# A change to a kernel

A Trainium2 kernel in raw Bass. Each change is traced through the code before it is run; then its result is given, and at the end why.

## The inputs

From the reference program:

~~~python
kernel_name = 'mk_adj_resnorm_d4_adj_64_10cda7'
~~~

The reference program's inputs, by name, type and shape:

~~~text
x: float32 [4096, 64]
adj: float32 [4096, 4096]
L0_gnn_weight: float32 [4, 64, 64]
L1_gnn_W_gat: float32 [64, 64]
L1_gnn_a_gat: float32 [128, 1]
L1_gnn_w_ih_e: float32 [192, 128]
L1_gnn_w_hh_e: float32 [192, 64]
L1_gnn_b_ih_e: float32 [192]
L1_gnn_b_hh_e: float32 [192]
L1_gnn_w_ih_n: float32 [192, 64]
L1_gnn_w_hh_n: float32 [192, 64]
L1_gnn_b_ih_n: float32 [192]
L1_gnn_b_hh_n: float32 [192]
L2_gnn_weight: float32 [64, 64]
L2_gnn_bias: float32 [64]
L3_gnn_weight: float32 [64, 64]
L3_gnn_bias: float32 [64]
~~~

## The kernel

This version passes the check below. Parts that the changes do not touch are left out, as marked.

~~~python
from contextlib import ExitStack
import numpy as np
import concourse.bass as bass
from concourse import mybir
ALU = mybir.AluOpType
ACT = mybir.ActivationFunctionType
AX_X = mybir.AxisListType.X
F32 = mybir.dt.float32
BF16 = mybir.dt.bfloat16
I16 = mybir.dt.int16
U8 = mybir.dt.uint8
P = 128
N = 4096
F = 64
NB = N // P
QC = 1024
NQ = N // QC
GB = 4
NS = NB // GB
HALF = 512
CB = QC // P
RING = 4
SLOTS = NQ * NS
# ... lines 24 to 38 left out
def adjacency_stack(nc, adjT, x, xT, cheb_w, gatWT, gat_a2, wieT, wheT, bie, bhe, winT, whnT, bin_, bhn,
                    w2, b2, w3, b3, out):
    adj_slots = adjT.rearrange("(g k p) (q c) -> p g k q c", k=GB, p=P, c=QC)
    codes_dram = nc.dram_tensor("codes", [SLOTS, 2, P, GB * HALF], U8, kind="Internal").ap()
    ctx = ExitStack()
    with ctx:
# ... lines 45 to 48 left out
        ps = ctx.enter_context(nc.psum_tensor("ps", [P, 8, HALF], F32))
        WORK = 26 * 1024
        ring = sb("ring", [P, RING, GB, QC])
        X = sb("X", [P, NB, F])
        Y = sb("Y", [P, NB, F])
        room_f = sb("room_f", [P, CB, F])
        stage_words = sb("stage_words", [P, 2 * GB * P])
        turn_in = sb("turn_in", [P, QC])
        diag = sb("diag", [P, NB])
        degrees = sb("degrees", [P, NB, 2])
        edge_sum = sb("edge_sum", [P, NB])
        stats = sb("stats", [P, 10, NB])
# ... lines 61 to 85 left out
        fold = sb("fold", [P, F])
        at = [0]
        def carve(words, reset=None):
            if reset is not None:
                at[0] = reset
            a = at[0]
            at[0] += words
            assert at[0] <= WORK, at[0]
            return work[:, a:a + words]
        T1 = carve(NB * F, 0).rearrange("p (b f) -> p b f", f=F)
        T2_words = carve(NB * F)
# ... lines 97 to 99 left out
        sets = [carve(2 * GB * QC // 2) for _ in range(2)]
        present, signs = (w.bitcast(BF16).rearrange("p (t k c) -> p t k c", t=2, k=GB) for w in sets)
        mask, later = (w[:, 0:GB * HALF].bitcast(BF16).rearrange("p (t k c) -> p t k c", t=2, k=GB) for w in sets)
        xT_parts = [w[0:F, GB * HALF:2 * GB * HALF] for w in sets]
        codes = carve(2 * GB * HALF // 4).bitcast(U8).rearrange("p (t k c) -> p t k c", t=2, k=GB)
        row_sum = carve(NQ * QC).rearrange("p (q c) -> p q c", c=QC)
        count_in = carve(QC)
        spare = work[:, WORK - 2 * GB * QC:WORK].rearrange("p (r k c) -> p r k c", r=2, k=GB)
        assert at[0] <= WORK - 2 * GB * QC
        more_words = carve(2 * 2 * QC // 2, 0)
        less_words = carve(2 * 2 * QC // 2)
        negs_words = carve(2 * 2 * QC)
        more, less = (w.bitcast(BF16).rearrange("p (t k c) -> p t k c", t=2, k=2) for w in (more_words, less_words))
        negs = negs_words.rearrange("p (t k c) -> p t k c", t=2, k=2)
        parts2 = carve(NB * 3 * F // 2).bitcast(BF16).rearrange("p (b n) -> p b n", n=3 * F)
        hid = carve(CB * 8 * F).rearrange("p (c g n) -> p c g n", c=CB, g=2)
        parts = carve(NB * 3 * F // 2).bitcast(BF16).rearrange("p (b n) -> p b n", n=3 * F)
        weighted_in = carve(QC)
        hT = carve(QC)[0:F + 1, :]
        h2T = carve(HALF)
        own = carve(GB * P).rearrange("p (k c) -> p k c", k=GB)
        shares = carve(CB * P).rearrange("p (c n f) -> p c n f", c=CB, n=2)
        small = carve(16 * 2 * CB).rearrange("p (i c n) -> p i c n", i=16, c=CB)
        gate_words = carve(CB * 2 * F)
# ... lines 124 to 132 left out
        fold_hi = carve(4 * HALF, 0).rearrange("p (i c) -> p i c", c=HALF)
        aggT = carve(N // 2)
        angles = carve(3 * QC).rearrange("p (u c) -> p u c", u=3)
        fold_odd = carve(8 * HALF).rearrange("p (i c) -> p i c", c=HALF)
        assert at[0] == 11 * QC
        U = carve(NB * U_COLS).rearrange("p (b f) -> p b f", f=U_COLS)
        U_E, U_POS, U_NEG, U_B, U_A = range(F, F + 5)
        dist_region = carve(N)
        UT = dist_region[0:ROWS, :]
        signs_w = dist_region[MOVE:MOVE + 3, 0:N // 2].bitcast(BF16)
        signs_m = dist_region[MOVE:MOVE + 3, N // 2:N].bitcast(BF16)
        VT = carve(N)[0:ROWS, :]
        logs = [stage_words[:], carve(QC), turn_in[:]]
# ... lines 146 to 152 stand in the diff
        def strip(quad):
            return ring[:, 2 + quad % 2].rearrange("p k (t c) -> p (k t) c", c=HALF)
        def strip_part(quad, t):
            return ring[:, 2 + quad % 2].rearrange("p k (i t c) -> p t (k i) c", i=2, t=2)[:, t]
        def own_blocks(slot, s):
            first = slot[:, 0, s * GB * P:(s * GB + 1) * P]
            return bass.AP(first.tensor, first.offset, [first.ap[0], (QC + P, GB), (1, P)])
# ... lines 160 to 172 left out
        units, off_units, own_units = [], [], []
        for five in range(UNITS // 5):
            for kind in "OODOD" if five < UNITS // 5 - 1 else "OOODD":
                left, stream = (off_left, off_units) if kind == "O" else (own_left, own_units)
                u = Unit(len(units), *left.pop(0))
                u.place = len(stream)
                stream.append(u)
                units.append(u)
# ... lines 181 to 184 left out
        ends = [u for u in units if u.last]
        for stream in (off_units, own_units):
            done = 0
            for u in stream:
                u.kept_before = done
                if u.last:
                    done = ends.index(u) + 1
        for u in units:
            u.sums = 4 if u.off else 5
            u.edges = ring[:, 0, u.place % 4, :] if u.off else ring[:, 1, u.place % 2, :]
        for u in off_units:
            u.offs = u.place
            u.quad = u.place // GB
            u.cols = slice(u.place % GB * P, (u.place % GB + 1) * P)
# ... lines 199 to 206 stand in the diff
        n = 0
        for quad, end in enumerate(quad_ends):
            n = max(n, end + 3, MOVED_AT[-1] + 2)
# ... lines 210 to 216 stand in the diff
            products_end.append(n - 1)
        def unit_at(n):
            return units[n] if 0 <= n < UNITS else None
        def off_at(n):
            u = unit_at(n)
            return u if u and u.off else None
        PAIRS = 2 * NS
        L2_TILES = [(Q, s) for part in ((0, 1, 2, 3), (4, 5), (6, 7)) for Q in (0, 1) for s in part]
        L2_TILES += [(Q, s) for Q in (2, 3) for s in range(NS)]
# ... lines 226 to 232 stand in the diff
        def dve_decays(i):
            return max(i - ACT_ONLY, 0)
        block = ctx.enter_context(nc.Block())
        loaded = [sem(f"loaded{r}") for r in range(RING)]
        consts_in = sem("consts_in")
# ... lines 238 to 305 left out
        sum2_copied = sem("sum2_copied")
        sum2_turned = sem("sum2_turned")
        sum2_read = sem("sum2_read")
# ... lines 309 to 317 left out
        dist_ready = sem("dist_ready")
        raised = sem("raised")
# ... lines 320 to 360 left out
        class Tile:
            def __init__(self, t):
                self.t = t
                self.p, rest = divmod(t, SLOTS)
# ... lines 365 to 373 left out
                self.ranked = self.t if self.p == 0 else self.t - SLOTS if self.p == 2 else None
# ... lines 375 to 377 left out
        tiles = [Tile(t) for t in range(3 * SLOTS)]
# ... lines 379 to 381 left out
        for a in tiles:
            want = (a.q, a.g)
            if a.t % SLOTS == 0:
# ... lines 385 to 392 left out
            else:
                a.slot = held.index(want)
# ... lines 395 to 397 left out
            a.room = ring[:, a.slot] if a.slot < RING else spare[:, a.slot - RING]
# ... lines 399 to 406 left out
        def _(sp):
            def wait_for_last_use(t):
                sp.wait_ge(tile_multiplied, t + 1)
                sp.wait_ge(tile_masked, t + 1)
                if t >= SLOTS:
                    sp.wait_ge(tile_signed, min(t + 1 - SLOTS, SLOTS))
            for a in tiles:
# ... lines 414 to 417 left out
                sp.dma_start(a.room, adj_slots[:, a.g:a.g + 1, :, a.q:a.q + 1, :].rearrange(
# ... lines 419 to 431 left out
            for u in range(2):
                sp.wait_ge(codes_stored[u], SLOTS * 16)
            sp.wait_ge(pair_used, 2 + 2 * SLOTS)
            for i, (Q, s) in enumerate(L2_TILES):
# ... lines 436 to 441 left out
                src = codes_dram[Q * NS + s:Q * NS + s + 1].rearrange("a h p n -> p (a h) n")
# ... lines 443 to 453 left out
            def load_strip(quad):
                J, I = units[quad_ends[quad]].J, units[quad_ends[quad]].I
                for t in range(2):
                    first = t * HALF + quad % 2 * 2 * P
                    src = adj_slots[:, I * 2:(I + 1) * 2, :, J:J + 1, first:first + 2 * P].rearrange(
                        "p g k b c -> p (g k) (b c)")
                    sp.dma_start(strip_part(quad, t), src).then_inc(strip_in[quad % 2], 16)
            sp.wait_ge(pair_used, 2 + 2 * (SLOTS - RING + 2))
# ... lines 462 to 465 left out
            for r in (2, 3):
                sp.wait_ge(pair_used, 2 + 2 * (SLOTS - RING + r + 1))
                load_strip(r - 2)
            turns = [(own_units[i - 2].n + 1, 0, i) for i in range(2, len(own_units))]
            turns += [(off_units[i - 3].n + 1, 1, i) for i in range(4, len(off_units), 2)]
            turns += [(quad_ends[q - 2] + 1, 2, q) for q in range(2, len(quad_ends))]
            for done, kind, i in sorted(turns):
# ... lines 473 to 482 left out
        def _(pool):
# ... lines 484 to 497 left out
            step(nc.gpsimd.memset(fold[:], 0.0))
            diagonal(fold[:], 0, 1.0, F)
            diagonal(fold[:], -F, 1.0, F)
# ... lines 501 to 517 left out
            for i in range(SLOTS):
# ... lines 519 to 523 left out
            def copy_last_signs(h):
                cols = slice(3 * QC + h * HALF, 3 * QC + (h + 1) * HALF)
                pool.wait_ge(ut_copied, 4 + h)
                nc.gpsimd.tensor_scalar(signs_w[:, cols], UT[F:F + 3, cols], -FAR / DIST_SCALE, None,
                                        ALU.mult).then_inc(last_signs_copied, 1)
                pool.wait_ge(vt_tail_copied, 4 + h)
                pool.wait_ge(last_signs_copied, 2 * h + 1)
                nc.gpsimd.tensor_copy(signs_m[:, cols], VT[F:F + 3, cols]).then_inc(last_signs_copied, 1)
                pool.wait_ge(last_signs_copied, 2 * h + 2)
            for u in units:
                pool.wait_ge(g_made, u.n + 1)
                if u.off:
                    pool.wait_ge(edges_in[0][u.place // 2 % 2], (u.place // 4 + 1) * 16)
# ... lines 537 to 545 stand in the diff
                if n == 0:
                    pe.wait_ge(weights_made, 1)
                if n >= 2:
                    pe.wait_ge(first_read, n - 1)
                pe.wait_ge(xT_in[n // 2], 16)
                for c in range(8):
                    b = n * 8 + c
                    part = xT_parts[n // 2][:, b % (NB // 2) * P:(b % (NB // 2) + 1) * P]
# ... lines 554 to 573 left out
            def count(a):
                u = a.t % 2
                pe.wait_ge(tile_masked, a.t + 1)
                pe.wait_ge(tile_signed, a.t - SLOTS + 1)
                if a.own:
                    pe.wait_ge(diag_masked, 2 * (2 * (a.turn - NQ) + a.g % 2 + 1))
                if a.s == 0:
                    if a.turn == NQ:
                        pe.wait_ge(codes_made, 2 * SLOTS)
                    else:
                        pe.wait_ge(counts_copied, a.turn - NQ)
                for k in (0, 2):
                    st, sp_ = a.s == 0 and k == 0, a.s == NS - 1 and k == 2
                    for h in range(2):
                        cols = slice(h * HALF, (h + 1) * HALF)
# ... lines 589 to 593 left out
            def turn(n):
                last = tiles[n * NS]
                pe.wait_ge(product_copied, 2 * (n + 1))
                for c in range(CB):
                    mm = nc.tensor.matmul(ps[:, last.banks + c // 4, (c % 4) * P:(c % 4 + 1) * P],
                                          turn_in[:, c * P:(c + 1) * P], turn_w[:, last.p, :], start=True, stop=True)
# ... lines 600 to 612 left out
            for a in tiles:
# ... lines 614 to 623 left out
                for pair in range(2):
                    for h in range(2):
                        start, stop = a.s == 0 and pair == 0, a.s == NS - 1 and pair == 1
                        cols = slice(h * HALF, (h + 1) * HALF)
                        for i in range(2):
                            k = 2 * pair + i
                            mm = nc.tensor.matmul(ps[i * F:(i + 1) * F, a.banks + h, :], rows_of(a, k),
                                                  a.room[:, k, cols], start=start, stop=stop)
# ... lines 632 to 634 left out
                if a.t == 2 * SLOTS:
# ... lines 636 to 646 left out
            pe.wait_ge(row_added, 4 * SLOTS)
            pe.wait_ge(codes_made, 4 * SLOTS)
            for b in range(NB):
# ... lines 650 to 663 left out
            def score(n):
# ... lines 665 to 668 left out
                for c in range(CB):
                    mm = nc.tensor.matmul(ps[:, 5, 2 * c:2 * c + 2], turn_in[:, c * P:(c + 1) * P], w_score[:],
# ... lines 671 to 679 left out
            def hidden(n, blocks):
                pe.wait_ge(sums_weighted, n + 1)
                pe.wait_ge(scores_read, n + 1)
                for c in blocks:
# ... lines 684 to 688 left out
                    nc.tensor.matmul(ps[:, bank, 0:3 * F], turn_in[:, cols], w_edge[:], start=False, stop=True,
# ... lines 690 to 692 left out
            def turn_rows(n):
# ... lines 694 to 696 left out
                for j in range(CB // 2):
                    two = Y[:, n * CB + 2 * j:n * CB + 2 * j + 2, :].rearrange("p c f -> p (c f)")
# ... lines 699 to 706 left out
            for q in range(NQ):
                for m in range(PAIRS):
# ... lines 709 to 727 left out
                    for i in range(2):
# ... lines 729 to 732 left out
                        for h in range(2):
                            cols = slice(h * HALF, (h + 1) * HALF)
# ... lines 735 to 747 left out
            def decayed(i):
                Q, s = L2_TILES[i]
                pe.wait_ge(part_made[1][2], s // 2 + 1)
                pe.wait_ge(decay_act, i + 1)
                pe.wait_ge(decay_pool, i + 1)
                if dve_decays(i + 1):
                    pe.wait_ge(decay_dve, dve_decays(i + 1))
                if s == 0 and Q < 2:
                    for copied in sums_copied:
                        pe.wait_ge(copied, 2 * NQ)
                if s == 0 and Q == 2:
                    pe.wait_ge(hid_read, NB)
                    pe.wait_ge(support_read, NQ)
                for k in range(GB):
                    for h in range(2):
                        w = decay[i % 2][:, k, h * HALF:(h + 1) * HALF].bitcast(BF16)
                        nc.tensor.matmul(ps[:, 2 * Q + h, :], parts2[:, s * GB + k, 0:2 * F], w,
                                         start=s == 0 and k == 0, stop=False)
                for k in (0, 2):
                    for h in range(2):
                        for t in range(2):
                            w = decay[i % 2][:, k + t, h * HALF:(h + 1) * HALF].bitcast(BF16)
                            mm = nc.tensor.matmul(ps[t * F:(t + 1) * F, 2 * Q + h, :],
                                                  parts2[:, s * GB + k + t, 2 * F:3 * F], w,
                                                  start=False, stop=s == NS - 1 and k == 2)
                mm.then_inc(decay_used, 1)
# ... lines 774 to 780 stand in the diff
                pe.wait_ge(ext_ready, n + 1)
                for c in range(CB):
                    mm = nc.tensor.transpose(ps[:, 2 * n + c // 4, (c % 4) * P:(c % 4 + 1) * P], U[:, n * CB + c, :],
                                             ident[:])
                mm.then_inc(uv_ready, 1)
# ... lines 786 to 789 left out
            def turn_last_nodes(h):
                if h == 0:
                    pe.wait_ge(ext_ready, NQ)
                    pe.wait_ge(moved_kept, NQ - 1)
                else:
                    wait_for_copies(4)
                for c in range(GB):
                    mm = nc.tensor.transpose(ps[:, 7, c * P:(c + 1) * P], U[:, 3 * CB + h * GB + c, :], ident[:])
                mm.then_inc(uv_ready, 1)
            turn_h(3)
            score(3)
            decayed(0)
            spread_shares(3)
            turn_rows(2)
            decayed(1)
            hidden(3, range(4))
            supports(2)
            hidden(3, range(4, CB))
            for i in range(2, 12):
# ... lines 809 to 820 stand in the diff
                if u.n >= 2:
                    pe.wait_ge(sum_made, u.n - 1)
                for h in range(2):
                    cols = slice(u.I * QC + h * HALF, u.I * QC + (h + 1) * HALF)
                    mm = nc.tensor.matmul(ps[:, u.banks + h, :], UT[:, u.rows * P:(u.rows + 1) * P], VT[:, cols],
                                          start=True, stop=True)
                mm.then_inc(dist_ready, 1)
            def push_apart(u):
# ... lines 829 to 833 left out
                for h in range(2):
                    cols = slice(u.I * QC + h * HALF, u.I * QC + (h + 1) * HALF)
                    mm = nc.tensor.matmul(ps[:, u.banks + h, :], signs_w[:, u.rows * P:(u.rows + 1) * P],
                                          signs_m[:, cols], start=False, stop=True, skip_group_check=True)
                mm.then_inc(far_added, 1)
            def move_x(n):
# ... lines 840 to 846 stand in the diff
                    b = n * CB + c
                    mm = nc.tensor.matmul(ps[:, 7, c * F:(c + 1) * F], UT[0:F, b * P:(b + 1) * P], w3_sb[:],
                                          start=True, stop=True)
                mm.then_inc(moved_made, 1)
            def turn_g(u, h):
                if h == 0:
                    pe.wait_ge(g_made, u.n + 1)
# ... lines 854 to 860 stand in the diff
                mm.then_inc(g_turned, 1)
            def gather(u):
                pe.wait_ge(weighted, u.n + 1)
                pe.wait_ge(points_made, 2 * (u.J + 1))
                if u.first and u.kept_before:
                    pe.wait_ge(direct_added, u.kept_before)
                for h in range(2):
                    mm = nc.tensor.matmul(ps[h * F:(h + 1) * F, u.sums, :], points[:, u.rows, :],
                                          u.edges[:, h * HALF:(h + 1) * HALF], start=u.first, stop=u.last)
                mm.then_inc(gathered, 1)
            def mirror_products(quad, c):
                u = units[quad_ends[quad]]
                if c == 0:
                    pe.wait_ge(points_made, 2 * (u.I + 1))
                    pe.wait_ge(mirror_weighted, 2 * GB * (quad + 1))
                    if quad:
                        pe.wait_ge(mirror_added, quad)
                    else:
                        pe.wait_ge(moved_kept, NQ)
                for t in range(2):
                    mm = nc.tensor.matmul(ps[t * F:(t + 1) * F, 7, 0:2 * P], points[:, u.I * CB + c, :],
                                          folded[quad % 2][c // 4][:, c % 4, t * 2 * P:(t + 1) * 2 * P],
# ... lines 883 to 890 stand in the diff
                if unit_at(n + 1):
                    distances(units[n + 1])
                if off_at(n - 2):
                    turn_g(units[n - 2], 1)
                if unit_at(n - 2):
                    gather(units[n - 2])
                for quad, c in products[n]:
                    mirror_products(quad, c)
                if off_at(n - 1):
# ... lines 900 to 907 stand in the diff
            for n in range(NQ):
                for j in range(GB):
                    for h in range(2):
                        cols = slice(n * HALF + j * P, n * HALF + (j + 1) * P)
                        mm = nc.tensor.matmul(ps[:, 2 * n + h, j * P:(j + 1) * P], aggT[h * F:(h + 1) * F, cols],
                                              spread[h * F:(h + 1) * F, :], start=True, stop=True)
                mm.then_inc(agg_turned, 1)
        def copy_product(act, n):
# ... lines 916 to 919 left out
            nc.scalar.activation(turn_in[:, HALF:QC], ps[:, last.banks + 1, :], ACT.Copy).then_inc(product_copied, 1)
        def split_act(act):
            for t in range(NQ + 2):
                for m in range(3):
                    n = t - m
                    if 0 <= n < NQ:
# ... lines 926 to 930 left out
                        rest = (Y if m else X)[:, blocks, :]
                        nc.scalar.activation(parts[:, blocks, m * F:(m + 1) * F], rest, ACT.Copy).then_inc(
# ... lines 933 to 937 left out
        def _(act):
# ... lines 939 to 971 left out
            def make_signs(a):
                u = a.t % 2
                waits_for_tile(act, a)
                if a.t - SLOTS >= 2:
                    act.wait_ge(counts_made, a.t - SLOTS - 1)
                else:
                    act.wait_ge(first_read, 5)
                    act.wait_ge(rank_ready, 2 * SLOTS)
                nc.scalar.activation(signs[:, u].rearrange("p k c -> p (k c)"), a.room.rearrange("p k c -> p (k c)"),
                                     ACT.Sign).then_inc(tile_signed, 1)
            def copy_counts(n):
# ... lines 983 to 985 left out
                nc.scalar.activation(count_in, ps[:, 6:8, :].rearrange("p h c -> p (h c)"), ACT.Copy).then_inc(
# ... lines 987 to 997 left out
            for u in range(2):
                act.wait_ge(codes_stored[u], SLOTS * 16)
# ... lines 1000 to 1003 left out
            def copy_sums(n):
# ... lines 1005 to 1007 left out
                nc.scalar.activation(weighted_in[:, HALF:QC], ps[:, 1, :], ACT.Copy).then_inc(sums_copied[1], 1)
                nc.scalar.activation(turn_in[:, HALF:QC], ps[:, 3, :], ACT.Copy).then_inc(sums_copied[1], 1)
            def copy_h(n):
# ... lines 1011 to 1013 left out
                nc.scalar.activation(hT[0:F, :], ps[0:F, 6:8, :].rearrange("p h c -> p (h c)"), ACT.Copy).then_inc(
# ... lines 1015 to 1019 left out
            def read_hidden(n, blocks):
                if n:
                    act.wait_ge(layer1_sum, n)
                for c in blocks:
# ... lines 1024 to 1026 left out
                    nc.scalar.activation(hid[:, c, :, 2 * F:4 * F], halves[:, :, 2 * F:4 * F], ACT.Copy).then_inc(
# ... lines 1028 to 1035 left out
            def copy_rows(n):
# ... lines 1037 to 1039 left out
                nc.scalar.activation(h2T, ps[:, 4, :], ACT.Copy).then_inc(h2T_copied, 1)
            def read_supports(n):
# ... lines 1042 to 1044 left out
                nc.scalar.activation(support[:].rearrange("p c f -> p (c f)"), ps[:, 4, :], ACT.Copy,
                                     scale=CODE_SCALE).then_inc(support_read, 1)
            def part2(n, m):
# ... lines 1048 to 1052 left out
                nc.scalar.activation(parts2[:, blocks, m * F:(m + 1) * F], support[:], ACT.Copy).then_inc(
# ... lines 1054 to 1086 left out
            def make_decays(i):
# ... lines 1088 to 1091 left out
                nc.scalar.activation(decay[i % 2][:, 0:blocks, :].rearrange("p k (h c) -> p k h c", h=2),
                                     code_in[:, i % RING, :, 0:blocks, :].rearrange("p h k c -> p k h c"), ACT.Copy,
                                     scale=128.0).then_inc(decay_act, 1)
            def copy_sums2(Q):
                act.wait_ge(decay_used, ends_at(Q) + 1)
                if Q:
# ... lines 1098 to 1104 stand in the diff
                act.wait_ge(var_made[2], quarters_in[-1] + 1)
                nc.scalar.activation(stats[:, 4, blocks], stats[:, 3, blocks], ACT.Ln).then_inc(root2_made, 1)
                act.wait_ge(root2_made, 2 * g + 1)
                nc.scalar.activation(stats[:, 5, blocks], stats[:, 4, blocks], ACT.Exp, scale=-0.5).then_inc(
                    root2_made, 1)
            def copy_nodes(n):
                act.wait_ge(vt_copied, n + 1)
                cols = slice(n * QC, (n + 1) * QC)
                banks = ps[:, 2 * n:2 * n + 2, :].rearrange("p h c -> p (h c)")
                nc.scalar.activation(UT[:, cols], banks[0:ROWS], ACT.Copy, scale=-2.0 * DIST_SCALE).then_inc(
                    ut_copied, 1)
                nc.scalar.activation(VT[F:ROWS, cols], banks[MOVE:U_COLS], ACT.Copy).then_inc(vt_tail_copied, 1)
                nc.scalar.activation(signs_w[:, cols], banks[F:F + 3], ACT.Copy, scale=2.0 * FAR).then_inc(
                    signs_copied, 1)
                nc.scalar.activation(signs_m[:, cols], banks[MOVE:MOVE + 3], ACT.Copy).then_inc(signs_copied, 1)
# ... lines 1120 to 1148 left out
            for i in range(14, SLOTS):
                make_decays(i)
                if i in SUM_AT:
                    copy_sums2(SUM_AT.index(i))
                if i in ROOT_AT:
# ... lines 1154 to 1160 stand in the diff
                nc.scalar.activation(UT[:, cols], ps[0:ROWS, 7, :], ACT.Copy, scale=-2.0 * DIST_SCALE).then_inc(
                    ut_copied, 1)
                nc.scalar.activation(VT[F:ROWS, cols], ps[MOVE:U_COLS, 7, :], ACT.Copy).then_inc(vt_tail_copied, 1)
            def raise_dist(u):
                act.wait_ge(dist_ready, u.n + 1)
# ... lines 1166 to 1169 left out
            raise_dist(units[0])
            copy_nodes(2)
            for n in range(LAST_PERIOD):
# ... lines 1173 to 1178 left out
                if u:
                    act.wait_ge(prod_made, u.n + 1)
                    nc.scalar.activation(u.log, u.log, ACT.Ln, bias=TINY_PROD, scale=1.0).then_inc(log_made, 1)
                    if u.n >= 3:
                        act.wait_ge(weighted, u.n - 2)
                        w = units[u.n - 3]
                        if w.off:
                            act.wait_ge(g_turned, 2 * w.offs + 2)
                    act.wait_ge(log_made, u.n + 1)
                    nc.scalar.activation(u.angle, u.log, ACT.Exp, scale=0.5).then_inc(root_made, 1)
                if unit_at(n + 1):
# ... lines 1190 to 1199 stand in the diff
                for c in range(CB):
                    b = n * CB + c
                    ins = nc.scalar.activation(Y[:, b, :], ps[:, 2 * n + c // GB, c % GB * P + F:(c % GB + 1) * P],
                                               ACT.Copy, scale=kc[:, b:b + 1])
                ins.then_inc(sums_scaled, 1)
# ... lines 1205 to 1219 left out
            def square_rows(n):
                act.wait_ge(centred, n + 1)
                blocks = slice(n * CB, (n + 1) * CB)
                nc.scalar.activation(rooms[1][:, blocks, :], Y[:, blocks, :], ACT.Square).then_inc(far_squared, 1)
            def scale_rows(n):
# ... lines 1225 to 1232 left out
                for b in range(n * CB, (n + 1) * CB):
                    ins = nc.scalar.activation(X[:, b, :], Y[:, b, :], ACT.Copy, scale=stats[:, 8, b:b + 1])
# ... lines 1235 to 1256 left out
        def _(dve):
# ... lines 1258 to 1265 left out
            def norm_sums(n, squares):
# ... lines 1267 to 1272 left out
                rows = Y[:, blocks, :]
# ... lines 1274 to 1285 left out
            def norm_rows(l, n):
                blocks = slice(n * CB, (n + 1) * CB)
                V.tensor_tensor(X[:, blocks, :], Y[:, blocks, :],
# ... lines 1289 to 1294 left out
            def make_weights():
                dve.wait_ge(consts_in, N_PUTS * 16)
                dve.wait_ge(consts_made, 1)
                for p in range(3):
                    V.tensor_copy(turn_w[:, p, 0:F], fold[:])
# ... lines 1300 to 1309 left out
                V.tensor_copy(spread[:, 0:F], fold[:])
# ... lines 1311 to 1313 left out
            def read_first(n):
                dve.wait_ge(first_ready, n + 1)
                V.tensor_tensor(Y[:, n * 8:(n + 1) * 8, :], ps[:, 4 + n % 2, :].rearrange("p (c f) -> p c f", f=F),
# ... lines 1317 to 1326 left out
            def copy_product_dve(n):
# ... lines 1328 to 1331 left out
                V.tensor_copy(turn_in[:, 0:HALF], ps[:, last.banks, :]).then_inc(product_copied, 1)
            def read_turned(n):
# ... lines 1334 to 1345 left out
                V.tensor_tensor(Y[:, last.blocks, :], turned_rows[:, :, F:2 * F], Y[:, last.blocks, :],
# ... lines 1347 to 1355 left out
            def add_rows(a, k):
                edges = a.room[:, k, :]
# ... lines 1358 to 1365 left out
            def make_masks(a):
# ... lines 1367 to 1369 left out
                if n == SLOTS:
                    dve.wait_ge(counts_made, SLOTS)
                first = a.half * HALF
                V.tensor_scalar(mask[:, u], a.room[:, :, first:first + HALF], 0.0, None, ALU.not_equal).then_inc(
# ... lines 1374 to 1387 left out
            def make_presence(a):
                u, n = a.t % 2, a.t - SLOTS
                if n >= 2:
                    dve.wait_ge(counts_made, n - 1)
                else:
                    dve.wait_ge(rank_ready, 2 * SLOTS)
                V.tensor_scalar(present[:, u], a.room, 0.0, None, ALU.not_equal).then_inc(mask_made, 1)
# ... lines 1395 to 1397 left out
                dve.wait_ge(mask_made, SLOTS + n + 1)
# ... lines 1399 to 1427 left out
            V.tensor_copy(edge_sum[:], ps[:, 2, 0:NB]).then_inc(rows_read, 1)
            def split():
                for t in range(NQ + 1):
                    for m in range(2):
                        n = t - m
                        if 0 <= n < NQ:
# ... lines 1434 to 1437 left out
                            V.tensor_tensor(Y[:, blocks, :], (Y if m else X)[:, blocks, :],
# ... lines 1439 to 1456 left out
            def copy_sums(n):
# ... lines 1458 to 1460 left out
                V.tensor_copy(weighted_in[:, 0:HALF], ps[:, 0, :]).then_inc(sums_copied[0], 1)
                V.tensor_copy(turn_in[:, 0:HALF], ps[:, 2, :]).then_inc(sums_copied[0], 1)
# ... lines 1463 to 1516 left out
            def end_gate(n):
# ... lines 1518 to 1521 left out
                V.tensor_tensor(Y[:, blocks, :], gate[:, :, 0, :], X[:, blocks, :], ALU.add).then_inc(layer1_sum, 1)
            def centre_rows(l, n):
# ... lines 1524 to 1526 left out
                step(V.tensor_reduce(stats[:, 0, blocks], Y[:, blocks, :], AX_X, ALU.add))
                step(V.tensor_scalar(stats[:, 1, blocks], stats[:, 0, blocks], 1.0 / F, None, ALU.mult))
                step(V.tensor_tensor(Y[:, blocks, :], Y[:, blocks, :],
                                     stats[:, 1, blocks].unsqueeze(2).broadcast_to(wide), ALU.subtract))
            def row_spread(l, n):
                step = row_step(l, n, 3)
                blocks = slice(n * CB, (n + 1) * CB)
                step(V.tensor_tensor(square_rooms[l], Y[:, blocks, :], Y[:, blocks, :], ALU.mult))
# ... lines 1535 to 1537 left out
            def scale_rows1(n):
# ... lines 1539 to 1542 left out
                V.tensor_tensor(Y[:, blocks, :], Y[:, blocks, :],
# ... lines 1544 to 1604 left out
                dve.wait_ge(decay_used, i - 1)
                V.tensor_scalar(decay[i % 2][:, 2, :].rearrange("p (h c) -> p h c", h=2),
                                code_in[:, i % RING, :, 2, :], 128.0, None, ALU.mult).then_inc(decay_dve, 1)
            def copy_sums2(Q):
                dve.wait_ge(decay_used, ends_at(Q) + 1)
                if Q:
# ... lines 1611 to 1617 stand in the diff
                    count[0] += 1
                    ins.then_inc(scale2_steps, 1)
                    dve.wait_ge(scale2_steps, count[0])
                blocks = slice(GROUPS[g][0] * CB, (GROUPS[g][-1] + 1) * CB)
                tmp, total, var, room2, inv, norm2, gap, row_scale = (
                    stats[:, i, blocks] for i in (0, 2, 3, 4, 5, 6, 7, 9))
# ... lines 1624 to 1631 left out
                step(V.tensor_scalar(gap, norm2, -1.0, 1.0, ALU.mult, ALU.add))
                step(V.scalar_tensor_tensor(room2, gap, -1.0, gap, ALU.mult, ALU.max))
# ... lines 1634 to 1638 left out
                step(V.tensor_scalar(U[:, blocks, U_POS], gap, 0.0, None, ALU.is_ge))
                step(V.tensor_scalar(U[:, blocks, U_NEG], gap, 0.0, None, ALU.is_lt))
# ... lines 1641 to 1644 left out
                for n in GROUPS[g]:
                    rows = slice(n * CB, (n + 1) * CB)
                    V.tensor_tensor(U[:, rows, 0:F], Y[:, rows, :],
                                    stats[:, 9, rows].unsqueeze(2).broadcast_to(wide), ALU.mult).then_inc(ext_ready, 1)
            def copy_nodes(n):
                dve.wait_ge(uv_ready, n + 1)
                V.tensor_copy(VT[0:F, n * QC:(n + 1) * QC],
                              ps[0:F, 2 * n:2 * n + 2, :].rearrange("p h c -> p (h c)")).then_inc(vt_copied, 1)
            def copy_last_nodes(h):
                dve.wait_ge(uv_ready, 4 + h)
                V.tensor_copy(VT[0:F, 3 * QC + h * HALF:3 * QC + (h + 1) * HALF], ps[0:F, 7, :]).then_inc(vt_copied, 1)
# ... lines 1656 to 1662 stand in the diff
                                ALU.add).then_inc(bias_added, 1)
                centre_rows(2, Q)
            copy_sums(3)
            join_gate(2)
            end_gate(2)
# ... lines 1668 to 1689 left out
            for i in range(14, SLOTS):
                make_decays(i)
                if i in SUM_AT:
                    copy_sums2(SUM_AT.index(i))
                if i in READ_AT:
                    read_sums2(READ_AT.index(i))
                if i in SPREAD_AT:
                    row_spread(2, SPREAD_AT.index(i))
                if i in SCALE_AT:
# ... lines 1699 to 1705 stand in the diff
                V.scalar_tensor_tensor(u.log, ps[:, u.banks:u.banks + 2, :].rearrange("p h c -> p (h c)"), 0.0, u.log,
                                       ALU.max, ALU.mult).then_inc(prod_made, 1)
            def mirror_weights(u, h):
                dve.wait_ge(g_turned, 2 * u.offs + h + 1)
                if u.place % GB == 0 and h == 0:
                    dve.wait_ge(strip_in[u.quad % 2], (u.quad // 2 + 1) * 32)
                    if u.quad >= 2:
                        dve.wait_ge(mirrored, u.quad - 1)
                V.tensor_tensor(folded[u.quad % 2][h][:, :, u.cols], ps[:, 6, :].rearrange("p (b c) -> p b c", c=P),
                                strip(u.quad)[:, h * GB:(h + 1) * GB, u.cols], ALU.mult).then_inc(mirror_weighted, 1)
# ... lines 1716 to 1721 left out
            def add_direct(u):
                dve.wait_ge(gathered, u.n + 1)
                wait_for_sums()
                sums = aggT[:, u.I * HALF:(u.I + 1) * HALF]
                V.tensor_tensor(sums, sums, ps[:, u.sums, :], ALU.add).then_inc(direct_added, 1)
                sums_added[0] += 1
            def add_mirror(quad, u):
                dve.wait_ge(mirrored, quad + 1)
                wait_for_sums()
                first = u.J * HALF + quad % 2 * 2 * P
# ... lines 1732 to 1734 left out
            def keep_moved(n):
                dve.wait_ge(moved_made, n + 1)
                V.tensor_copy(x_moved[:, n * CB:(n + 1) * CB, :].rearrange("p c f -> p (c f)"),
# ... lines 1738 to 1744 left out
            def make_scales():
# ... lines 1746 to 1748 left out
                step(V.tensor_scalar(kx, gap, MIN_NORM, -0.5, ALU.max, ALU.mult))
                step(V.tensor_tensor(kx, kx, stats[:, 0, :], ALU.mult))
                step(V.tensor_tensor(kc, kx, U[:, :, U_A], ALU.mult))
                step(V.tensor_tensor(kc, kc, gap, ALU.mult))
                V.tensor_scalar(kc, kc, -DIST_SCALE, None, ALU.mult).then_inc(scales_made, 1)
            multiply(units[0])
            make_points(0)
            copy_nodes(2)
            for n in range(LAST_PERIOD):
# ... lines 1758 to 1760 left out
                if n - 1 in products_end[:-1]:
                    quad = products_end.index(n - 1)
                    add_mirror(quad, units[quad_ends[quad]])
# ... lines 1764 to 1768 left out
                if off_at(n - 2):
                    mirror_weights(units[n - 2], 0)
                u = unit_at(n)
                if u:
                    dve.wait_ge(root_made, u.n + 1)
                    dve.wait_ge(far_added, u.n + 1)
                    V.scalar_tensor_tensor(u.angle, ps[:, u.banks:u.banks + 2, :].rearrange("p h c -> p (h c)"), 0.0,
                                           u.angle, ALU.max, ALU.add).then_inc(sum_made, 1)
# ... lines 1777 to 1796 stand in the diff
                    make_scales()
                if off_at(n - 2):
                    mirror_weights(units[n - 2], 1)
            add_mirror(len(quad_ends) - 1, units[quad_ends[-1]])
            dve.wait_ge(direct_added, len(ends))
            dve.wait_ge(mirror_added, len(quad_ends))
# ... lines 1803 to 1805 left out
            move, room = rooms
            def move_rows(n):
# ... lines 1808 to 1810 left out
                step(V.tensor_tensor(room[:, blocks, 0:F - 1], X[:, blocks, 1:F], sums[:, :, 0:F - 1], ALU.mult))
                step(V.tensor_scalar(room[:, blocks, F - 1:F], sums[:, :, F - 1:F], -0.5, None, ALU.mult))
                dve.sem_inc(sums_read, 1)
                step(V.tensor_reduce(stats[:, 0, blocks], room[:, blocks, :], AX_X, ALU.add))
                step(V.tensor_tensor(stats[:, 0, blocks], stats[:, 0, blocks], kx[:, blocks], ALU.mult))
                for b in range(n * CB, (n + 1) * CB):
                    ins = V.scalar_tensor_tensor(move[:, b, :], x_moved[:, b, :], stats[:, 0, b:b + 1], b3_sb[:],
# ... lines 1818 to 1820 left out
                V.tensor_tensor(move[:, blocks, :], move[:, blocks, :], Y[:, blocks, :], ALU.add).then_inc(move_made, 1)
            def sum_move(n):
                blocks = slice(n * CB, (n + 1) * CB)
                dve.wait_ge(move_squared, n + 1)
                step(V.tensor_reduce(stats[:, 1, blocks], room[:, blocks, :], AX_X, ALU.add))
# ... lines 1826 to 1847 left out
            def add_rows3(n):
                blocks = slice(n * CB, (n + 1) * CB)
                dve.wait_ge(move_made, n + 1)
                for b in range(n * CB, (n + 1) * CB):
                    ins = V.scalar_tensor_tensor(Y[:, b, :], move[:, b, :], stats[:, 5, b:b + 1], X[:, b, :],
                                                 ALU.mult, ALU.add)
                step(ins)
                step(V.tensor_reduce(stats[:, 9, blocks], Y[:, blocks, :], AX_X, ALU.add))
                step(V.tensor_scalar(stats[:, 9, blocks], stats[:, 9, blocks], 1.0 / F, None, ALU.mult))
                V.tensor_tensor(Y[:, blocks, :], Y[:, blocks, :],
                                stats[:, 9, blocks].unsqueeze(2).broadcast_to([P, CB, F]), ALU.subtract).then_inc(
                                    centred, 1)
            def sum_spread(n):
                blocks = slice(n * CB, (n + 1) * CB)
                dve.wait_ge(far_squared, n + 1)
                V.tensor_reduce(stats[:, 7, blocks], room[:, blocks, :], AX_X, ALU.add).then_inc(spread_summed, 1)
# ... lines 1864 to 1890 left out
def lay_out(x, adj, L0_gnn_weight, L1_gnn_W_gat, L1_gnn_a_gat, L1_gnn_w_ih_e, L1_gnn_w_hh_e, L1_gnn_b_ih_e,
# ... lines 1892 to 1895 left out
    def nodes(a):
        return np.ascontiguousarray(np.asarray(a).reshape(NB, P, F).transpose(1, 0, 2))
# ... lines 1898 to 1908 left out
def kernel(**inputs):
# ... lines 1910 to 1915 left out
    out = nc.dram_tensor("out_nodes", (P, NB, F), F32, kind="ExternalOutput").ap()
# ... lines 1917 to 1919 left out
~~~

## The check

Each version is built for the chip and then run in the instruction-level simulator with its race detector on. The run must end, and the outputs must be finite and agree with the reference within bounds. A version can fail by a data race, a semaphore race, a deadlock, NaN or inf, wrong values, a read of memory that it has not written, or a refusal by the build. The simulator fills memory that was never written with NaN and refuses most reads of bytes that still belong to an earlier tile.

## Change 1, to the kernel above

~~~diff
--- before.py
+++ after.py
@@ -146,7 +146,9 @@
         kc, kx = stats[:, 4, :], stats[:, 6, :]
         fold_lo = Y[:].rearrange("p b f -> p (b f)").rearrange("p (i c) -> p i c", c=HALF)
         folded = [(fold_odd[:, 0:4, :], fold_odd[:, 4:8, :]), (fold_lo, fold_hi)]
-        x_moved = carve(NB * F).rearrange("p (b f) -> p b f", f=F)
+        x_moved_words = carve(NB * F)
+        x_moved = x_moved_words.rearrange("p (b f) -> p b f", f=F)
+        sums2_in = [turn_in[:]] * 3 + [x_moved_words[:, 0:QC]]
         points = ring[:, 1, 2:4, :].rearrange("p k c -> p (k c)").rearrange("p (b f) -> p b f", f=F)
         rooms = [fold_odd[:, 4 * i:4 * i + 4, :].rearrange("p i c -> p (i c)").rearrange("p (b f) -> p b f", f=F)
                  for i in range(2)]
@@ -199,8 +201,9 @@
         quad_ends = [u.n for u in off_units if u.place % GB == GB - 1]
         LAST_PERIOD = UNITS + 3
         COPIED = (1, 2, 3, 5)
-        MOVED_AT = (1, 2, 3, 9)
+        MOVED_AT = (2, 3, 4, 10)
         ROWS_AT = 4
+        LAST_AT = 6
         POINTS_AT = [1, 8, 11]
         products = [[] for _ in range(LAST_PERIOD)]
         products_end = []
@@ -210,7 +213,7 @@
             left = list(range(CB))
             while left:
                 turns = sum(units[i].off for i in (n - 1, n - 2) if i < UNITS)
-                room = len(left) if end == quad_ends[-1] else 2 if turns == 2 or quad == 0 else 1
+                room = len(left) if end == quad_ends[-1] else 3 if quad == 0 else 2 if turns == 2 else 1
                 products[n] += [(quad, c) for c in left[:room]]
                 left = left[room:]
                 n += 1
@@ -226,7 +229,8 @@
         def ends_at(Q):
             return L2_TILES.index((Q, NS - 1))
         SUM_AT, READ_AT, SPREAD_AT = (15, 17, 25), (17, 19, 27), (18, 20, 28)
-        TURN_AT, OUT_AT = (22, 23, 31), (24, 25)
+        TURN_AT, OUT_AT = (22, 23, 30), (24, 25)
+        FOLD_BANKS = (0, 2, 4, 7)
         GROUPS = ((0, 1), (2,), (3,))
         ROOT_AT, SCALE_AT = (21, 29), (22, 30)
         ACT_ONLY = 8
@@ -537,9 +541,9 @@
                 else:
                     pool.wait_ge(edges_in[1][u.place % 2], (u.place // 2 + 1) * 16)
                 nc.gpsimd.tensor_tensor(u.edges, u.edges, u.angle, ALU.mult).then_inc(weighted, 1)
-                if u.n in (8, 10):
+                if u.n in (LAST_AT + 3, LAST_AT + 5):
                     pool.wait_ge(weighted, u.n + 1)
-                    copy_last_signs((u.n - 8) // 2)
+                    copy_last_signs((u.n - LAST_AT - 3) // 2)
         @block.tensor
         def _(pe):
             def first(n):
@@ -774,7 +778,8 @@
             def fold_sums(Q):
                 pe.wait_ge(sum2_copied, 2 * (Q + 1))
                 for c in range(CB):
-                    mm = nc.tensor.matmul(ps[:, 2 * Q, c * F:(c + 1) * F], turn_in[:, c * P:(c + 1) * P], fold[:],
+                    mm = nc.tensor.matmul(ps[:, FOLD_BANKS[Q], c * F:(c + 1) * F], sums2_in[Q][:, c * P:(c + 1) * P],
+                                          fold[:],
                                           start=True, stop=True)
                 mm.then_inc(sum2_turned, 1)
             def turn_nodes(n):
@@ -809,12 +814,6 @@
                 decayed(i)
             turn_rows(3)
             supports(3)
-            for i in range(12, SLOTS):
-                decayed(i)
-                if i in SUM_AT:
-                    fold_sums(SUM_AT.index(i))
-                if i in TURN_AT:
-                    turn_nodes(TURN_AT.index(i))
             def distances(u):
                 if u.first:
                     wait_for_copies(COPIED[u.I])
@@ -840,7 +839,7 @@
                 if n:
                     pe.wait_ge(moved_kept, n)
                 else:
-                    pe.wait_ge(sum2_copied, 2 * NQ)
+                    pe.wait_ge(sum2_read, NQ)
                 if n >= 2:
                     wait_for_copies(COPIED[n])
                 for c in range(CB):
@@ -854,7 +853,7 @@
                 if u.offs or h:
                     pe.wait_ge(mirror_weighted, 2 * u.offs + h)
                 else:
-                    pe.wait_ge(sum2_read, NQ)
+                    pe.wait_ge(sum2_copied, 2 * NQ)
                 for c in range(GB):
                     mm = nc.tensor.transpose(ps[:, 6, c * P:(c + 1) * P],
                                              u.angle[:, (h * GB + c) * P:(h * GB + c + 1) * P], ident[:])
@@ -883,8 +882,14 @@
                                           start=c == 0, stop=c == CB - 1)
                 if c == CB - 1:
                     mm.then_inc(mirrored, 1)
-            distances(units[0])
-            fold_sums(NQ - 1)
+            for i in range(12, SLOTS - 1):
+                decayed(i)
+                if i in SUM_AT:
+                    fold_sums(SUM_AT.index(i))
+                if i in TURN_AT:
+                    turn_nodes(TURN_AT.index(i))
+                if i == SLOTS - 3:
+                    distances(units[0])
             for n in range(LAST_PERIOD):
                 if unit_at(n):
                     push_apart(units[n])
@@ -900,8 +905,12 @@
                     turn_g(units[n - 1], 0)
                 if n in MOVED_AT:
                     move_x(MOVED_AT.index(n))
-                if n in (5, 7):
-                    turn_last_nodes((n - 5) // 2)
+                if n in (LAST_AT, LAST_AT + 2):
+                    turn_last_nodes((n - LAST_AT) // 2)
+                if n == 0:
+                    decayed(SLOTS - 1)
+                if n == 1:
+                    fold_sums(NQ - 1)
             pe.wait_ge(sum_made, UNITS)
             pe.wait_ge(direct_added, len(ends))
             pe.wait_ge(mirror_added, len(quad_ends))
@@ -1098,7 +1107,7 @@
                     act.wait_ge(sum2_turned, Q)
                 else:
                     act.wait_ge(hid_ready, NB)
-                nc.scalar.activation(turn_in[:, HALF:QC], ps[:, 2 * Q + 1, :], ACT.Copy).then_inc(sum2_copied, 1)
+                nc.scalar.activation(sums2_in[Q][:, HALF:QC], ps[:, 2 * Q + 1, :], ACT.Copy).then_inc(sum2_copied, 1)
             def root2(g):
                 quarters_in = GROUPS[g]
                 blocks = slice(quarters_in[0] * CB, (quarters_in[-1] + 1) * CB)
@@ -1154,7 +1163,6 @@
                     root2(ROOT_AT.index(i))
                 if i - 1 in OUT_AT:
                     copy_nodes(OUT_AT.index(i - 1))
-            copy_sums2(NQ - 1)
             def copy_last_nodes(h):
                 act.wait_ge(vt_copied, 4 + h)
                 cols = slice(3 * QC + h * HALF, 3 * QC + (h + 1) * HALF)
@@ -1190,10 +1198,12 @@
                     raise_dist(units[n + 1])
                 if u:
                     nc.scalar.activation(u.log, u.log, ACT.Exp, scale=-0.5).then_inc(inv_made, 1)
-                if n == 3:
+                if n == 0:
+                    copy_sums2(NQ - 1)
+                if n == 4:
                     root2(2)
-                if n in (6, 8):
-                    copy_last_nodes((n - 6) // 2)
+                if n in (LAST_AT + 1, LAST_AT + 3):
+                    copy_last_nodes((n - LAST_AT) // 2)
             def scale_sums(n):
                 act.wait_ge(sums_read, n + 1)
                 act.wait_ge(scales_made, 1)
@@ -1611,7 +1621,7 @@
                     dve.wait_ge(sum2_turned, Q)
                 else:
                     dve.wait_ge(hid_ready, NB)
-                V.tensor_copy(turn_in[:, 0:HALF], ps[:, 2 * Q, :]).then_inc(sum2_copied, 1)
+                V.tensor_copy(sums2_in[Q][:, 0:HALF], ps[:, 2 * Q, :]).then_inc(sum2_copied, 1)
             def scale2(g):
                 count = [g * SCALE2_STEPS]
                 def step(ins):
@@ -1656,7 +1666,7 @@
             def read_sums2(Q):
                 dve.wait_ge(sum2_turned, Q + 1)
                 blocks = slice(Q * CB, (Q + 1) * CB)
-                V.tensor_tensor(Y[:, blocks, :], ps[:, 2 * Q, :].rearrange("p (c f) -> p c f", f=F), Y[:, blocks, :],
+                V.tensor_tensor(Y[:, blocks, :], ps[:, FOLD_BANKS[Q], :].rearrange("p (c f) -> p c f", f=F), Y[:, blocks, :],
                                 ALU.add).then_inc(sum2_read, 1)
                 dve.wait_ge(sum2_read, Q + 1)
                 V.tensor_tensor(Y[:, blocks, :], Y[:, blocks, :], b2_sb[:].unsqueeze(1).broadcast_to(wide),
@@ -1699,7 +1709,7 @@
                     scale2(SCALE_AT.index(i))
                 if i in OUT_AT:
                     copy_nodes(OUT_AT.index(i))
-            copy_sums2(NQ - 1)
+            gap = stats[:, 7, :]
             gap = stats[:, 7, :]
             def multiply(u):
                 dve.wait_ge(raised, u.n + 1)
@@ -1777,20 +1787,22 @@
                 if unit_at(n + 1):
                     multiply(units[n + 1])
                 if n == 0:
+                    copy_sums2(NQ - 1)
+                if n == 1:
                     read_sums2(NQ - 1)
-                if n == 1:
+                if n == 2:
                     row_spread(2, NQ - 1)
-                if n == 2:
+                if n == 3:
                     dve.wait_ge(decay_used, SLOTS)
                     V.memset(aggT[:], 0.0).then_inc(sums_cleared, 1)
-                if n == 4:
+                if n == 5:
                     scale2(2)
                 if ROWS_AT <= n < ROWS_AT + NQ:
                     norm_rows(2, n - ROWS_AT)
                 if n - 1 in MOVED_AT:
                     keep_moved(MOVED_AT.index(n - 1))
-                if n in (6, 8):
-                    copy_last_nodes((n - 6) // 2)
+                if n in (LAST_AT + 1, LAST_AT + 3):
+                    copy_last_nodes((n - LAST_AT) // 2)
                 if n in POINTS_AT:
                     make_points(POINTS_AT.index(n) + 1)
                 if n == POINTS_AT[-1] + 2:
~~~

### Trace

1. The hunks in order.
 - `x_moved` gets a name for its flat words, and `sums2_in` is `turn_in` for Q 0 to 2 and `x_moved_words[:, 0:QC]` for Q=3.
 - `MOVED_AT` shifts by one and `LAST_AT = 6` is new. Quad 0 takes three mirror products a period.
 - `TURN_AT[2]` goes 31 to 30. `FOLD_BANKS = (0, 2, 4, 7)`, so only Q=3 changes bank (6 to 7).
 - Pool: `copy_last_signs` at units 9 and 11.
 - PE: `fold_sums` uses the new rooms and banks. The tail loop runs 12..30 after the definitions, with `distances(units[0])` after i=29. `decayed(31)` goes to the end of period 0 and `fold_sums(3)` to the end of period 1. `turn_last_nodes` is at 6 and 8.
 - PE waits: `move_x(0)` and the first `turn_g` swap `sum2_read` and `sum2_copied`.
 - ACT and DVE: `copy_sums2(3)` moves into period 0; `read_sums2(3)`, `row_spread`, the memset, `scale2(2)`, `root2(2)` and the last copies each move one later. A duplicate `gap` line appears.

2. Operands and names. `carve` returns an SBUF AP, so `sums2_in[3]` is [P, 1024] F32, legal for ACT and DVE writes and as a stationary operand. `x_moved` was already carved, so no space is added. `copy_last_nodes((n - LAST_AT) // 2)` at 7 and 9 gives 0 and 1; Pool's (9-9)//2 and (11-9)//2 give 0 and 1. The duplicate `gap` is harmless.

3. Does the tail deadlock around i=29..31? In `dve_decays` tiles the DVE waits `decay_used, i - 1`: tile 30 needs 29, tile 31 needs 30. PE gives 30 after `decayed(29)`. `distances(units[0])` then waits for node copies; ACT makes copies 0 and 1 after its tiles 25 and 26, well before. `turn_nodes(2)` at i=30 waits `ext_ready` 3, produced by `scale2(1)` on DVE at i=30, ahead of DVE's tile 31. Its `root2(1)` is at ACT's i=29, fed by `row_spread` at 28. No link comes back to PE beyond `decay_used` 29. This closes.

4. Period 0. ACT: `raise_dist(units[0])` (dist_ready 1), `copy_nodes(2)` behind `vt_copied` 3, which DVE issues before its loop on `uv_ready` 3, already posted at i=30. PE: `push_apart(0)`, `distances(units[1])`, `decayed(31)`. DVE: sum of unit 0 (root_made 1, far_added 1), `multiply(units[1])` on raised 2, then `copy_sums2(3)` on decay_used 32. ACT raises unit 1 on dist_ready 2 before its own `copy_sums2(3)`. No wait points forward to something queued behind it.

5. Period 1. PE: `distances(units[2])` needs sum_made 1 (DVE period 0), then `turn_g(units[0], 0)` waits g_made 1 and `sum2_copied` 8, then `fold_sums(3)`. The 8 comes from ACT and DVE in period 0. DVE's `read_sums2(3)` waits sum2_turned 4, posted at the end of PE's period 1; before it DVE needs raised 3, which needs dist_ready 3, issued earlier in that PE period. The maker of `g_made` is left out; nothing printed makes it wait for sum2_turned 4.

6. Banks 6 and 7. Q=3 sums sit in banks 6 and 7 until both copies finish. `turn_g` writes 6 after `sum2_copied` 8; `fold_sums(3)` writes 7 after its wait `2 * (Q + 1)` = 8. `move_x(0)` at period 2 writes bank 7 and waits `sum2_read` 4, after the DVE read. The swapped waits therefore match the swapped banks. Could `sum2_copied` reach 8 early? Each later copy on both engines waits `sum2_turned, Q`, so increments cannot mix rounds.

7. Banks 0 to 5. `distances(units[0])` now runs while group Q=3 is open. A matmul's start clears bits only in its own bank, so says the Trainium skill's PSUM page; the harm would come only if `u.banks + h` were 6 or 7. The assignment is left out, yet banks 4 and 5 are `u.sums`, 6 is `turn_g` and 7 is moves. `COPIED[u.I]` waits before the first unit. The old `fold_sums(3)` before period 0 also ordered PE behind `copy_nodes(1)`; now `dist_ready` to `raised` orders ACT there before unit 0's raise, and `multiply(units[0])` follows DVE's own copy. What `push_apart` waits for is left out.

8. Bank 4 for Q=2 is unchanged in value. `turn_nodes(2)` overwrites 4 and 5 behind `ext_ready` 3, after `read_sums2(2)`.

9. Is a source still live under early unit 0 and 1 writes? `parts2` starts at word 8192 (2048 + 2048 + 4096) and ends at 11264. `fold_odd` is 7168 to 11264. Its first write, `mirror_weights` in DVE period 2, waits g_turned 1, which PE issues in period 1 after `decayed(31)`. `angles` are 4096 to 7168, clear of `parts2`. The bases of `decay` and `code_in` are left out; a `decay` buffer under `angles` would make unit 0's Exp meet `decayed(31)`. The memset's `decay_used` 32 guard on `aggT` (2048 to 4096) suggests decays below 4096. If `code_in` is the 4096 words of `negs`, its slots meet the angles as tiles 28, 29 and 30, each ordered by the decays before `dist_ready` 1 and 2.

10. `turn_in` is also `logs[2]`. Its last sum is Q=2, folded at i=25; unit 2 is raised after dist_ready 3. Putting Q=3 in `x_moved_words` removes the clash with that log. Those words are written after decay_used 32 and read by `fold_sums(3)`; `keep_moved(0)` first overwrites them at DVE period 3, behind moved_made 1 and thus behind sum2_read 4.

11. Later shifts. `row_spread` 2, `root2(2)` 4, `scale2(2)` 5, `norm_rows(2, 3)` 7: ordered. Moves 2, 3, 4 are kept at 3, 4, 5; `turn_last_nodes(0)` at PE 6 needs moved_kept 3 and ext_ready 4, both DVE 5. Copies come at 7, the second turn at 8, copies at 9, `move_x(3)` at 10, kept at 11. With `MOVED_AT[-1] + 2`, quad 0 products start at 12 and run 3, 3, 2, ending at 14. The old run began at 11 with two each and also ended at 14, so later quads keep their place.

12. `Y` is reused as `fold_lo` by quad 1. Off place 4 is unit 6, so its first write is DVE period 8; `norm_rows(2, 3)` reads `Y` at 7. The memset at 3 precedes any `direct_added`, since the first column to end has eight off units and ends past period 10.

13. Weighing: most moved pieces keep a printed wait. The riskiest new access is the write of Q=3 sums into `x_moved_words`, closed by `decay_used` 32 before it and `sum2_read, NQ` after it. The residue is a possible overlap of early angle or log writes with unseen decay storage, which would be a data race. The forecast is a pass.

Verdict before the run: it passes the check (chance of passing: 82 in 100).

### Result

The version passed the check.

## Why change 1 passed

A near version failed with a data race:

~~~text
RaceCondition: Single-core race (core 0)
WRITE(turn_in) without proper synchronization with prior op READ(turn_in) which is PE instruction #4834, but this WRITE is only synchronized with PE instructions through #4829.
Prior Instruction I-6896 :  PE Matmult wait:S[sum2_copied]>=8 out=[dt.float32@ps_set+3584:[[4096, 128], [1, 64]]] in=[dt.float32@fold_set:[[64, 128], [1, 64]], dt.float32@turn_in_set:[[1024, 128], [1, 128]]] start_tensor_calc=True stop_tensor_calc=True tile_size=(128, 128) tile_position=(0, 0) 
[cut]
~~~

From that version to this one:

~~~diff
--- before.py
+++ after.py
@@ -147,5 +147,7 @@
         fold_lo = Y[:].rearrange("p b f -> p (b f)").rearrange("p (i c) -> p i c", c=HALF)
         folded = [(fold_odd[:, 0:4, :], fold_odd[:, 4:8, :]), (fold_lo, fold_hi)]
-        x_moved = carve(NB * F).rearrange("p (b f) -> p b f", f=F)
+        x_moved_words = carve(NB * F)
+        x_moved = x_moved_words.rearrange("p (b f) -> p b f", f=F)
+        sums2_in = [turn_in[:]] * 3 + [x_moved_words[:, 0:QC]]
         points = ring[:, 1, 2:4, :].rearrange("p k c -> p (k c)").rearrange("p (b f) -> p b f", f=F)
         rooms = [fold_odd[:, 4 * i:4 * i + 4, :].rearrange("p i c -> p (i c)").rearrange("p (b f) -> p b f", f=F)
@@ -777,5 +779,6 @@
                 pe.wait_ge(sum2_copied, 2 * (Q + 1))
                 for c in range(CB):
-                    mm = nc.tensor.matmul(ps[:, FOLD_BANKS[Q], c * F:(c + 1) * F], turn_in[:, c * P:(c + 1) * P], fold[:],
+                    mm = nc.tensor.matmul(ps[:, FOLD_BANKS[Q], c * F:(c + 1) * F], sums2_in[Q][:, c * P:(c + 1) * P],
+                                          fold[:],
                                           start=True, stop=True)
                 mm.then_inc(sum2_turned, 1)
@@ -1105,5 +1108,5 @@
                 else:
                     act.wait_ge(hid_ready, NB)
-                nc.scalar.activation(turn_in[:, HALF:QC], ps[:, 2 * Q + 1, :], ACT.Copy).then_inc(sum2_copied, 1)
+                nc.scalar.activation(sums2_in[Q][:, HALF:QC], ps[:, 2 * Q + 1, :], ACT.Copy).then_inc(sum2_copied, 1)
             def root2(g):
                 quarters_in = GROUPS[g]
@@ -1619,5 +1622,5 @@
                 else:
                     dve.wait_ge(hid_ready, NB)
-                V.tensor_copy(turn_in[:, 0:HALF], ps[:, 2 * Q, :]).then_inc(sum2_copied, 1)
+                V.tensor_copy(sums2_in[Q][:, 0:HALF], ps[:, 2 * Q, :]).then_inc(sum2_copied, 1)
             def scale2(g):
                 count = [g * SCALE2_STEPS]
~~~

The weakest place is the room for quarter 3's sums. `fold_sums(NQ - 1)` now runs at the end of PE period 1, after `distances(units[2])`. `turn_in[:]` is also `logs[2]`, so its next writer is likely the raise of unit 2 (the lines that pick the log are left out). That write is released by `act.wait_ge(dist_ready, u.n + 1)`, that is 3, which PE posts before the fold.

The near version kept the fold in `turn_in`. Its blamed reader waits `sum2_copied` >= 8 and writes word 3584 = 7 × 512, bank 7: the first quarter-3 fold. The writer was synchronised through PE #4829 and the reader is #4834. Between them fit exactly the four transposes of `turn_g(units[0], 0)`.

Here `sums2_in = [turn_in[:]] * 3 + [x_moved_words[:, 0:QC]]` keeps quarter 3 out of the log. The next printed writer of those words, `keep_moved(0)` in DVE period 3, follows `pe.wait_ge(sum2_read, NQ)`.

In the kernel before, the fold stood ahead of the period loop, so `dist_ready` 3 covered it. The rule, from the message and code: a wait orders only the instructions up to the one that increments.

The trace in hindsight. The forecast was right, and step 10 decided it: `turn_in` "is also `logs[2]`", so the new room "removes the clash with that log". The near run shows that clash. Recounted: quad 0 products at 12, 13 and 14 as three, three and two, `parts2` from 8192 to 11264, unit 6 as off place 4, `keep_moved(0)` in period 3. Step 5 leaned on the unseen maker of `g_made`, step 7 on unseen `u.banks` and the waits of `push_apart`, step 9 on unseen bases of `decay` and `code_in`, step 12 on the eight off units of the first column to end. The pass settles these doubts for the simulator; a chip was not run.

To carry over. When a read is moved later on its engine, list every alias of the buffer and check that the semaphore value releasing the next writer is posted after the moved read; if it is posted earlier, as `dist_ready` 3 was here, the wait no longer covers it.
